# A change to a kernel

A Trainium2 kernel in raw Bass. Each change is traced through the code before it is run; then its result is given, and at the end why.

## The inputs

From the reference program:

~~~python
kernel_name = 'mk_perceiver_d2_seqx_r2_5acb4f'
~~~

The reference program's inputs, by name, type and shape:

~~~text
x: float32 [32, 32, 512]
ctx_1024: float32 [32, 257, 512]
L0_xattn_Wq: float32 [512, 512]
L0_xattn_bq: float32 [512]
L0_xattn_Wk: float32 [512, 512]
L0_xattn_bk: float32 [512]
L0_xattn_Wv: float32 [512, 512]
L0_xattn_bv: float32 [512]
L0_xattn_Wo: float32 [512, 512]
L0_xattn_bo: float32 [512]
L0_attn_Wq: float32 [512, 512]
L0_attn_Wk: float32 [512, 512]
L0_attn_Wv: float32 [512, 512]
L0_attn_gate_w: float32 [512, 512]
L0_attn_gate_b: float32 [512]
L0_attn_p_w: float32 [512, 512]
L0_attn_p_b: float32 [512]
L0_attn_out_w: float32 [512, 512]
L0_attn_out_b: float32 [512]
L0_attn_clock_w: float32 [512, 16]
L0_attn_clock_b: float32 [16]
L0_attn_ln1_g: float32 [512]
L0_attn_ln1_b: float32 [512]
L0_attn_ln2_g: float32 [512]
L0_attn_ln2_b: float32 [512]
L0_attn_mlp_w1: float32 [512, 2048]
L0_attn_mlp_b1: float32 [2048]
L0_attn_mlp_w2: float32 [2048, 512]
L0_attn_mlp_b2: float32 [512]
L0_ffn_Wg: float32 [512, 2048]
L0_ffn_bg: float32 [2048]
L0_ffn_Wu: float32 [512, 2048]
L0_ffn_bu: float32 [2048]
L0_ffn_Wd: float32 [2048, 512]
L0_ffn_bd: float32 [512]
L0_ffn_Wq: float32 [512, 512]
L0_ffn_keys: float32 [4, 64, 2, 64]
L0_ffn_down_embed: float32 [2048, 512]
L0_ffn_up_embed: float32 [2048, 512]
L1_xattn_ln_g: float32 [512]
L1_xattn_ln_b: float32 [512]
L1_xattn_Wq: float32 [512, 1024]
L1_xattn_Wkv: float32 [512, 2048]
L1_xattn_Wm: float32 [512, 1024]
L1_xattn_Wo: float32 [1024, 512]
L1_xattn_bo: float32 [512]
L1_attn_A: float32 [128]
L1_attn_Wb: float32 [512, 128]
L1_attn_bb: float32 [128]
L1_attn_Wc: float32 [128, 512]
L1_attn_bc: float32 [512]
L1_attn_Wd: float32 [512, 512]
L1_attn_bd: float32 [512]
L1_attn_Wdelta: float32 [512, 128]
L1_attn_bdelta: float32 [128]
L1_ffn_fast_b: float32 [16, 16]
L1_ffn_w_fc: float32 [2048, 512]
L1_ffn_w_proj: float32 [512, 2048]
L1_ffn_u: float32 [2048, 16]
L1_ffn_v: float32 [16, 512]
L1_ffn_gate: float32 []
~~~

## The kernel

This version passes the check below. Parts that the changes do not touch are left out, as marked.

~~~python
import numpy as np
import concourse.bass as bass
from concourse import mybir
from contextlib import ExitStack
B, L, D = 32, 32, 512
N = B * L
M = 257
KT_ = D // 128
TT = N // 128
C2 = N // 512
F = 2048
NQ = F // 512
TOPK = int(2 * np.log(L))
NKEYS, NEXP, PH = 64, 2048, 4
HD1, H1 = 64, 16
INNER = HD1 * H1
CT = 256
NCH, CB = N // CT, CT // L
# ... lines 19 to 25 stand in the diff
    tabs = {}
    tabs["ident"] = np.eye(128)
    l = np.arange(32)
    f = np.concatenate([np.arange(17), np.arange(1, 16)])
    ang = 2 * np.pi * np.outer(l, f) / 32
    base = np.where(np.arange(32)[None, :] < 17, np.cos(ang), np.sin(ang))
    tabs["dft"] = np.kron(np.eye(4), base)
    wf = np.where((f == 0) | (f == 16), 1.0, 2.0)
    tabs["corr"] = np.tile((base * wf[None, :]).T / (32 * 512), (4, 1))
    tabs["own_batch"] = (p[:, None] // 32 == np.arange(4)[None, :]) * 1.0
    tabs["head_sum"] = (p[:, None] // 32 == np.arange(44)[None, :] - 12) * 1.0
    rot = np.zeros((128, 128))
    for i in range(0, 128, 2):
        rot[i, i + 1] = -1.0
        rot[i + 1, i] = 1.0
    tabs["rot"] = rot.T
    fr = np.exp(-np.arange(16, dtype=np.float32) * np.float32(np.log(10000.0) / 16))
    th = (np.arange(32, dtype=np.float32)[None, :] * fr[:, None]).astype(np.float32)
    tabs["cos"] = np.cos(th)[(p % 32) // 2]
    tabs["sin"] = np.sin(th)[(p % 32) // 2]
    tabs["causal"] = np.where(p[:, None] % 32 <= np.arange(32)[None, :], 0.0, -2.0 ** 99)
    tabs["iota"] = np.tile(np.arange(64.0), (128, 1))
    tabs["rank"] = np.tile(np.arange(8.0) - 8.0, (128, 1))
    dc = np.zeros((128, 128))
    dc[0, ::32] = 32.0
    dc[32, ::32] = 32.0
    tabs["dc"] = dc
    ex = np.zeros((128, 512))
    for c in range(512):
        ex[c // 32::32, c] = 1.0
    tabs["expand"] = ex
    tabs["eps"] = np.full((128, 1), EPS)
    tabs["eps2"] = np.full((128, 1), EPS * EPS)
    tabs["one"] = np.full((128, 1), 1.0)
    return {k: v.astype(np.float32) for k, v in tabs.items()}
TABLES = constant_tables()
TABLE_AT, at = {}, 0
for _k, _v in TABLES.items():
    TABLE_AT[_k] = (at, _v.shape[1])
    at += _v.shape[1]
TABLE_COLS = at
COLUMNS = [("L0_xattn_bv", 4), ("L0_xattn_bo", 4), ("L0_attn_gate_b", 4), ("L0_attn_p_b", 4), ("L0_attn_out_b", 4),
           ("L0_attn_ln1_g", 4), ("L0_attn_ln1_b", 4), ("L0_attn_ln2_g", 4), ("L0_attn_ln2_b", 4),
           ("L0_attn_mlp_b1", 16), ("L0_attn_mlp_b2", 4), ("L0_ffn_bg", 16), ("L0_ffn_bu", 16), ("L0_ffn_bd", 4),
           ("L1_xattn_ln_g", 4), ("L1_xattn_ln_b", 4), ("L1_xattn_bo", 4), ("L1_attn_A", 1), ("L1_attn_bb", 1),
           ("L1_attn_bc", 4), ("L1_attn_bd", 4), ("L1_attn_bdelta", 1), ("clock_b", 1), ("gate", 1)]
COLUMN_AT, at = {}, 0
for _k, _n in COLUMNS:
    COLUMN_AT[_k] = at
    at += _n
COLUMN_COLS = at
def perceiver(nc, dram, out):
    f32 = mybir.dt.float32
    u32 = mybir.dt.uint32
    ACT = mybir.ActivationFunctionType
    ALU = mybir.AluOpType
    AX = mybir.AxisListType
    ctx = ExitStack()
    with ctx:
        def sb(name, shape, dt=f32):
            return ctx.enter_context(nc.sbuf_tensor(name, shape, dt))
        def sem(name):
            return ctx.enter_context(nc.semaphore(name))
        consts = sb("consts", [128, TABLE_COLS])
# ... lines 90 to 188 left out
        act_bank_full, act_bank_free = sem("act_bank_full"), sem("act_bank_free")
# ... lines 190 to 222 left out
        UA, UV = Units(banks[0:4]), Units(banks[4:8])
        loads, slot_of, load_no, uses = [], {}, {}, [0] * 6
        turn = [0]
        def plan(name, src, slots=None):
            if slots is None:
# ... lines 228 to 248 left out
        for j in range(NQ):
            for name, src in ((("b1", j), rows4("L0_attn_mlp_w1", 0, 512 * j)), (("b2", j), rows4("L0_attn_mlp_w2", 512 * j))):
# ... lines 251 to 315 left out
        stage_out = [R[:, 5152:5152 + 4096].rearrange("p (b o t) -> p b o t", b=PAIRS, o=4),
                     XNf.rearrange("p (b o t) -> p b o t", b=PAIRS, o=4)]
# ... lines 318 to 371 left out
        def normed(eng, l, c):
            eng.wait_ge(act_bank_free, UA.at[("feat", l, c, 3)] + 1)
# ... lines 374 to 383 left out
        def _(pe):
# ... lines 385 to 391 left out
            def open_act(key):
                u = UA.new(key)
                if u >= 4:
                    pe.wait_ge(act_bank_free, u - 3)
# ... lines 396 to 401 left out
            def on_act(key):
                pe.wait_ge(act_bank_free, UA.at[key] + 1)
# ... lines 404 to 415 left out
            def token_rows(l, c):
                for t in range(4 * c, 4 * c + 4):
                    b = open_dve(("lt", l, t)) if c else open_act(("lt", l, t))
# ... lines 419 to 421 left out
            def features(l, c, key="feat"):
                if c:
                    on_dve(("lt", l, 7))
                else:
                    on_act(("lt", l, 3))
# ... lines 427 to 680 left out
            def down(name, j, ready, first, then=None):
                for c in range(C2):
                    pe.wait_ge(ready, first + 8 * j + (4 * c + 4 if (name, j) == ("b2", 0) else 7 + c))
                    for o in range(4):
                        b = open_dve((name, j, c, o))
                        split_linear(b, (name, j), o, hid_high, hid_low, c).then_inc(dve_bank_full, 1)
                        if c == C2 - 1:
                            piece_used[piece_no[((name, j), o)]] = (dve_bank_full, UV.n)
                            if then is not None and o == 1:
                                on_dve((name, j, 0, 3))
                                token_rows(then, 0)
            for j in range(NQ):
                for o, c in b1_order(j):
                    b = open_act(("b1", j, o, c))
                    split_linear(b, ("b1", j), o, xn_high, xn_low, c, (j, o) == (0, 0)).then_inc(act_bank_full, 1)
                    if c == C2 - 1:
                        piece_used[piece_no[(("b1", j), o)]] = (act_bank_full, UA.n)
# ... lines 698 to 838 left out
            def out_rows(pr):
                on_dve(("pv", 2 * pr + 1))
                b = open_act(("ot", pr))
                for i in range(2):
                    for half in range(2):
                        last = nc.tensor.transpose(b[:, tl(2 * i + half)], RDx["aot"][:, i, tl(half)], tab("ident"))
                last.then_inc(act_bank_full, 1)
# ... lines 846 to 857 left out
            def weighted(bb):
                i = bb % 2
                on_dve(("ptail", bb // 2))
                b = open_dve(("pv", bb))
                def part(lhs, rhs, first, row, stop):
                    for g in range(4):
                        for c in range(4):
                            a = 128 * (4 * (g // 2) + c) + 64 * (g % 2)
                            last = mm(b[32 * c:32 * c + 32, 64 * g:64 * g + 64], lhs[:, 128 * g + 32 * c:128 * g + 32 * c + 32],
                                      rhs[:, a:a + 64], start=(first and g == 0), stop=stop, tile_position=(row, 32 * c),
                                      skip_group_check=True)
                    return last
                part(RD["pt"][:, 2 * i], RD["vt"][:, 2 * i], True, 0, False)
                part(RD["pt"][:, 2 * i + 1], RD["vt"][:, 2 * i + 1], False, 0, False)
                part(RDx["ptail"][64 * i:64 * i + 33, 0], RD["vtail"][64 * i:64 * i + 33, 0], False, 64 * i, True
                     ).then_inc(dve_bank_full, 1)
            pe.wait_ge(S["d_wlo"], 1)
            memory(0, range(4))
            pe.wait_ge(S["d_wlo"], 2)
            memory(0, range(4, 7))
            features(3, 1)
            memory(0, range(7, 8))
            pe.wait_ge(S["d_llo"], 1)
            for h in range(2):
                b = open_act(("mrow", h))
                for k in range(4):
                    for i, (c_, w_) in enumerate(((last_high, wmh), (last_low, wmh), (last_high, wml))):
                        last = mm(b[0:32, :], c_[:, k, :], w_[:, h, k, :], start=(k == 0 and i == 0), stop=(k == 3 and i == 2))
                last.then_inc(act_bank_full, 1)
            projections()
            memory(1, range(EARLY))
            def output(cc):
                for h in range(2):
                    weight(("dw", h))
                for o in range(4):
                    b = open_dve(("dw", cc, o))
                    for k in range(8):
                        last = mm(b[:, 0:CT], W(("dw", k // 4))[:, k % 4, tl(o)], OUT1[:, k, :], start=(k == 0), stop=(k == 7))
                    last.then_inc(dve_bank_full, 1)
            for pr in range(PAIRS):
                b0, b1 = 2 * pr, 2 * pr + 1
                def fill(*units):
                    if pr + 1 < PAIRS:
                        memory(pr + 1, [o for o in units if pr or o >= EARLY])
                on_dve(("mem", pr, 3))
                on_act(("mem", pr, OT1 - 1))
                pe.wait_ge(q_full[pr % 2], 16 * (pr // 2 + 1))
                pe.wait_ge(S["d_self"], pr + 1)
                attention_scores(b0)
                value_blocks(b0)
                fill(0, 1)
                if pr:
                    out_rows(pr - 1)
                value_blocks(b1)
                attention_scores(b1)
                fill(2, 3)
                for half in range(2):
                    b = open_dve(("vtail", pr, half))
                    for o in range(4):
                        last = nc.tensor.transpose(b[:, tl(o)], RD["tail"][:, 4 * half + o, :], tab("ident"))
                    last.then_inc(dve_bank_full, 1)
                if pr and pr % (CB // 2) == 0:
                    on_act(("ot", pr - 1))
                    output(pr // (CB // 2) - 1)
                prob_blocks(b0)
                fill(4)
                prob_blocks(b1)
                fill(5)
                if pr == PAIRS - 1:
                    token_rows(4, 0)
                prob_tail(pr)
# ... lines 929 to 936 stand in the diff
                free_after_dve(("dw", h))
            for g_, (w, half) in enumerate(GROUPS):
                released[(w, half)] = (S["d_plo"], 4 * (g_ + 1))
            for h in range(2):
                released[("dm", h)] = (stage_done, 4 * (stage[0] + 1))
            on_dve(("dw", NCH - 1, 3))
            token_rows(4, 1)
            end_stage()
            def scale_row(key, at_):
                pe.wait_ge(S["f_rs"], 1)
                b = open_dve(("rs", key))
                for o in range(4):
                    last = mm(b[:, tl(o)], SCALE["rs"][:, 0, at_ + o:at_ + o + 1].to_broadcast([128, 128]), tab("ident"),
                              start=True, stop=True)
                last.then_inc(dve_bank_full, 1)
            pe.wait_ge(S["e_wdb"], 16)
            for c in range(C2):
                if c:
                    features(4, c)
                normed(pe, 4, c)
                b = open_act(("dl", c))
                linear(b[:, :], e_delta_b, slice(0, 128), Y, ch(c)).then_inc(act_bank_full, 1)
                if not c:
                    scale_row("p", 16)
                    scale_row(0, 0)
            for c in range(C2):
                b = open_dve(("bb", c))
                linear(b[:, :], e_delta_b, slice(128, 256), Y, ch(c)).then_inc(dve_bank_full, 1)
            pe.wait_ge(S["e_wd"], 16)
            pe.wait_ge(in_small, 112)
            def ed_first(o, c):
                b = open_dve(("ed", o, c))
                linear(b[:, :], e_d, tl(o), Y, ch(c), more=True)
                return b
            def ed_then(b, o, c):
                mm(b[:, :], RE["wc"][:, 0, tl(o)], RE["hh"][:, 0, ch(c)], start=False, stop=True).then_inc(dve_bank_full, 1)
            four = [(i, c) for i in range(2) for c in range(C2)]
            opened = [ed_first(*oc) for oc in four]
            pe.wait_ge(S["e_hh"], 1)
            for b, oc in zip(opened, four):
                ed_then(b, *oc)
            scale_row(1, 4)
            for oc in ((2, 0), (3, 0), (2, 1), (3, 1)):
                b = ed_first(*oc)
                if oc == (2, 1):
                    on_dve(("ed", 3, 0))
                    token_rows(5, 0)
                ed_then(b, *oc)
            features(5, 0)
            on_dve(("ed", 3, 1))
            token_rows(5, 1)
            end_stage()
            def low_rank_in(c):
                on_act(("feat", 5, c, 3))
                pe.wait_ge(S["f_vlo"], 1)
                b = open_act(("z", c))
                for k in range(4):
                    for i, (v_, y_) in enumerate(((0, Yh), (0, Yl), (1, Yh))):
                        last = mm(b[0:16, :], v_parts[:, v_, k, :], y_[:, k, ch(c)], start=(k == 0 and i == 0), stop=(k == 3 and i == 2))
                last.then_inc(act_bank_full, 1)
            def low_rank_mix(c):
                on_act(("z", c))
                b = open_act(("z2", c))
# ... lines 1000 to 1002 left out
            def f_up_main(j, c, o):
                b = open_act(("ff", j, c, o))
                for k in range(4):
                    for part in (Yh, Yl):
                        mm(b[:, :], block_tern(("ff", j))[:, k, tl(o)], part[:, k, ch(c)], start=(k == 0 and part is Yh), stop=False)
# ... lines 1008 to 1018 left out
            def f_down(j, c):
                pe.wait_ge(S["f_tern"], BLOCKS.index(("fp", j)) + 1)
                pe.wait_ge(S["f_lo"], 8 * j + 4 * c + 4)
                for o in range(4):
                    b = open_dve(("fp", j, c, o))
                    for k in range(4):
                        for part in (Hh, Hl):
                            last = mm(b[:, :], block_tern(("fp", j))[:, k, tl(o)], part[:, k, ch(c)],
                                      start=(k == 0 and part is Hh), stop=(k == 3 and part is Hl))
# ... lines 1028 to 1056 left out
        def _(act):
# ... lines 1058 to 1063 left out
            def copy_out(dst, src):
                fn(dst, src, ACT.Copy).then_inc(act_bank_free, 1)
# ... lines 1066 to 1080 left out
            def features(l, c, dst=None, key="feat"):
                spec = LNS[l]
                for k in range(4):
                    b = unit((key, l, c, k))
                    x = (spec["dst"] if dst is None else dst)[:, k, ch(c)]
                    if spec["g"] and dst is None:
                        fn(x, b[:, :], ACT.Identity, scale=col(spec["g"], k), bias=col(spec["b"], k)).then_inc(act_bank_free, 1)
# ... lines 1088 to 1140 left out
            def gate_half(o, c):
                fn(gate_buf[o % 2][:, ch(c)], unit(("bg", o, c))[:, :], ACT.Identity, bias=col("L0_attn_gate_b", o)
                   ).then_inc(act_bank_free, 1)
            def power_half(o, c):
                b = unit(("bp", o, c))
                fn(p_buf[o % 2][:, ch(c)], b[:, :], ACT.Identity, bias=col("L0_attn_p_b", o)).then_inc(act_bank_free, 1)
            deviations(0, 1)
            for c in range(C2):
# ... lines 1149 to 1152 left out
                fn(RB["ck"][0:16, 0, ch(c)], b[0:16, :], ACT.Identity, bias=col("clock_b", 0, 16)).then_inc(act_bank_free, 1)
                gate_half(0, c)
            act.wait_ge(act_bank_free, UA.at[("clock", C2 - 1)] + 1)
# ... lines 1156 to 1160 left out
            def gates_in(o):
                if o < 2:
                    act.wait_ge(act_bank_free, UA.at[("bg", o, C2 - 1)] + 1)
# ... lines 1164 to 1182 left out
            def norm_roots(o):
                fn(norms, unit(("n", o))[:, 0:128], ACT.Sqrt).then_inc(act_bank_free, 1)
# ... lines 1185 to 1205 left out
            for o in range(4):
                if o < 3:
                    gates_exp(o + 1)
                for h in range(4):
                    b = unit(("s", o, h))
                    fn(RB["p"][:, h, :], b[:, 0:256], ACT.Exp, scale=32 ** -0.5).then_inc(act_bank_free, 1)
# ... lines 1212 to 1225 left out
            def normed_high(c, k):
                act.wait_ge(act_bank_free, UA.at[("feat", 1, c, k)] + 1)
                fn(xn_high[:, k, ch(c)], XN[:, k, ch(c)], ACT.Copy).then_inc(S["x_high"], 1)
            def inputs(c):
                for k in range(4):
                    b = unit(("feat", 1, c, k))
                    fn(XN[:, k, ch(c)], b[:, :], ACT.Identity, scale=col(LNS[1]["g"], k), bias=col(LNS[1]["b"], k)
                       ).then_inc(act_bank_free, 1)
# ... lines 1234 to 1245 left out
            for j in range(NQ):
                for i, (o, c) in enumerate(b1_order(j)):
                    n = 8 * j + i
                    b = unit(("b1", j, o, c))
                    if n >= 2:
                        act.wait_ge(S["h_low"], n - 1)
                    fn(hid_raw[:, n % 2], b[:, :], ACT.Gelu, bias=col("L0_attn_mlp_b1", 4 * j + o)).then_inc(act_bank_free, 1)
                    act.wait_ge(act_bank_free, UA.at[("b1", j, o, c)] + 1)
# ... lines 1254 to 1258 left out
                    if c == C2 - 1:
                        split_high(piece_no[(("b1", j), o)] + PIECES)
# ... lines 1261 to 1297 left out
            for j in range(NQ):
                for o in range(4):
                    for c in range(C2):
# ... lines 1301 to 1304 left out
                        fn(RC["s"][:, u % 4, :], b[:, :], ACT.Silu, bias=col("L0_ffn_bg", 4 * j + o)
                           ).then_inc(act_bank_free, 1)
# ... lines 1307 to 1321 left out
            def hidden(j, t):
                b = unit(("ce", j, t))
                fn(SJ[j % 3][:, t % 4, ch(t // 4)], b[:, :], ACT.Silu).then_inc(act_bank_free, 1)
# ... lines 1325 to 1365 left out
                        act.wait_ge(*dp_used[n - 4])
                    act.wait_ge(slot_full[slot_of[name]], 16 * load_no[name])
                    fn(dp_high[:, n % 4], W(name)[:, :, tl(n % 4)], ACT.Copy).then_inc(S["d_phi"], 1)
            def exponentials(bb):
                for g in range(4):
                    x = 4 * (bb % 2) + g
                    b = unit(("sc", bb, g))
                    act.wait_ge(S["d_max"], 2 * bb + g // 2 + 1)
                    if bb >= 2:
                        act.wait_ge(dve_bank_full, UV.at[("ptail", bb // 2 - 1)] + 1)
                    else:
                        act.wait_ge(S["d_zero"], 2)
                    fn(RDa["p"][:, g, 320 * (bb % 2):320 * (bb % 2) + 289], b[:, 0:289], ACT.Exp, bias=small[:, 16 + x:17 + x], scale=HD1 ** -0.5,
                       accum_out=small[:, 24 + x:25 + x]).then_inc(act_bank_free, 1)
            def out_rows(pr):
                b = unit(("ot", pr))
                at_ = 64 * (pr % (CB // 2))
                copy_out(OUT1[:, :, at_:at_ + 64].rearrange("p o (i q) -> p i o q", i=2),
                         b[:, :].rearrange("p (i o q) -> p i o q", i=2, o=8))
            deviations(3, 1)
            fn(dx_high[:, :, ch(0)], XN[:, :, ch(0)], ACT.Copy).then_inc(S["d_xhi"], 1)
            for n in range(4):
                d_piece_high(n)
            memory(0, (0, 1, 4, 5, 6))
            for c, more in ((1, (7,)),):
                features(3, c)
                normed(act, 3, c)
                fn(dx_high[:, :, ch(c)], XN[:, :, ch(c)], ACT.Copy).then_inc(S["d_xhi"], 1)
                memory(0, more)
            for h in range(2):
                copy_out(last_rows[0:32, ch(h)], unit(("mrow", h))[0:32, :])
            for g_, (w, half) in enumerate(GROUPS):
                if g_ >= 2:
                    act.wait_ge(spilled[g_ % 2], 16 * (g_ // 2))
                elif g_ == 1:
                    act.wait_ge(S["d_xlo"], C2)
                for c in range(C2):
                    for o in range(4):
                        copy_out(stage_out[g_ % 2][:, 8 * c:8 * c + 8, o, :],
                                 unit((w, half, o, c))[:, :].rearrange("p (b t) -> p b t", t=64))
                        if c == C2 - 1:
                            d_piece_high(4 * g_ + o + 4)
                        elif 4 * g_ + o == 1:
                            copy_out(RDm["m256"], unit("m256")[:, 0:256].rearrange("p (o b) -> p o b", o=8))
                if g_ == 0:
                    split_high(1)
            memory(1, [o for o in (0, 1, 4, 5, 6, 7) if o < EARLY])
            for pr in range(PAIRS):
                b0, b1 = 2 * pr, 2 * pr + 1
                def fill(*units):
                    if pr + 1 < PAIRS:
                        memory(pr + 1, [o for o in units if pr or o >= EARLY])
                exponentials(b0)
                fill(0, 1)
                if pr:
                    out_rows(pr - 1)
                exponentials(b1)
                fill(4, 5, 6, 7)
                if pr + 2 < PAIRS:
                    split_high(pr + 2)
                for n in (2 * pr, 2 * pr + 1):
                    act.wait_ge(sums_full[n % 2], 16 * (n // 2 + 1))
                    fn(sum_in[n % 2], sum_in[n % 2], ACT.Abs, accum_out=SCALE["sums"][:, n // 16, n % 16:n % 16 + 1]
# ... lines 1429 to 1436 stand in the diff
            warm()
            end_stage()
            deviations(4, 1)
            for c in range(C2):
                if c:
                    features(4, c)
                b = unit(("dl", c))
                fn(RE["z"][:, 0, ch(c)], b[:, :], ACT.Identity, bias=col("L1_attn_bdelta")).then_inc(act_bank_free, 1)
            act.wait_ge(act_bank_free, UA.at[("dl", C2 - 1)] + 1)
            log1pexp(RE["z"][:, 0, :], RE["t"][:, 0, :], S["e_sp"])
            def ternary(n):
                act.wait_ge(S["f_round"], n + 1)
                fn(block_tern(BLOCKS[n]), block_raw(BLOCKS[n]), ACT.Sign).then_inc(S["f_tern"], 1)
            ternary(0)
            ternary(1)
            act.wait_ge(S["e_cum"], 2)
            fn(RE["sh"], RE["sh"], ACT.Exp, scale=-1.0)
            fn(RE["z"][:, 0, :], RE["z"][:, 1, :], ACT.Exp).then_inc(S["e_exp"], 1)
            act.wait_ge(in_small, 112)
            fn(v_parts[:, 0], vT, ACT.Copy).then_inc(S["f_vhi"], 1)
            for n in range(2, 4):
                ternary(n)
            def inputs(c):
                for k in range(4):
                    fn(Yh[:, k, ch(c)], unit(("feat", 5, c, k))[:, :], ACT.Copy).then_inc(S["f_yhi"], 1)
            warm()
            deviations(5, 0)
            inputs(0)
            end_stage()
            def low_rank_mix(c):
                fn(Z2[:, ch(c)], unit(("z2", c))[0:LR, :], ACT.Copy, scale=col("gate", 0, LR)).then_inc(S["f_zhi"], 1)
            deviations(5, 1)
            copy_out(RF["z"][0:16, 0, ch(0)], unit(("z", 0))[0:16, :])
            low_rank_mix(0)
            act.wait_ge(act_bank_free, UA.at[("z2", 0)] + 1)
            def f_up(j, c, outs=range(4)):
                if j:
                    act.wait_ge(dve_bank_full, UV.at[("fp", j - 1, c, 3)] + 1)
                for o in outs:
                    n = 8 * j + 4 * c + o
                    b = unit(("ff", j, c, o))
                    if n >= 4:
                        act.wait_ge(S["f_lo"], n - 3)
                    fn(RF["r"][:, n % 4, :], b[:, :], ACT.Relu, scale=SCALE["s"][:, 0, 4 * j + o:4 * j + o + 1]
                       ).then_inc(act_bank_free, 1)
                    act.wait_ge(act_bank_free, UA.at[("ff", j, c, o)] + 1)
                    fn(Hh[:, o, ch(c)], RF["r"][:, n % 4, :], ACT.Square).then_inc(S["f_hi"], 1)
            f_up(0, 0, (0, 1, 2))
            inputs(1)
            act.wait_ge(act_bank_free, UA.at[("feat", 5, 1, 3)] + 1)
            f_up(0, 0, (3,))
            copy_out(RF["z"][0:16, 0, ch(1)], unit(("z", 1))[0:16, :])
            low_rank_mix(1)
            act.wait_ge(act_bank_free, UA.at[("z2", 1)] + 1)
            f_up(0, 1)
            ternary(4)
            f_up(1, 0)
            ternary(5)
            f_up(1, 1)
            ternary(6)
            ternary(7)
            for j in range(2, NQ):
                f_up(j, 0)
                f_up(j, 1)
            end_stage()
        @block.vector
        def _(dve):
            end_stage, step = common(dve, dve_step)
            v = nc.vector
            def unit(key):
                u = UV.at[key]
                dve.wait_ge(dve_bank_full, u + 1)
                return UV.banks[u % 4]
            def on_act(key):
                dve.wait_ge(act_bank_free, UA.at[key] + 1)
            def stored(key):
                dve.wait_ge(dve_bank_free, UV.at[key] + 1)
            def row_bank(l, t):
                if t >= 4:
                    return unit(("lt", l, t))
                u = UA.at[("lt", l, t)]
                dve.wait_ge(act_bank_full, u + 1)
                return UA.banks[u % 4]
            def statistics(l, c):
                tiles = range(4 * c, 4 * c + 4)
                for t in tiles:
                    last = v.bn_stats(NS["st"][:, t, :], row_bank(l, t)[:, :])
                step(last)
# ... lines 1525 to 1531 stand in the diff
                std, std1 = NS["std"][:, 0, tiles], NS["std1"][:, 0, tiles]
                if spec["plain"]:
                    step(v.reciprocal(std1, std1))
                    v.tensor_tensor(NS["ratio"][:, 0, tiles], std, std1, ALU.mult)
                step(v.reciprocal(std, std))
# ... lines 1537 to 1542 stand in the diff
            def add_to_stream(key, o, c, bias=None):
                b = unit(key)
                x = XT[:, o, ch(c)]
                if bias is None:
                    v.tensor_tensor(x, b[:, :], x, ALU.add).then_inc(dve_bank_free, 1)
                else:
                    v.scalar_tensor_tensor(x, b[:, :], bias, x, ALU.add, ALU.add).then_inc(dve_bank_free, 1)
            def split_low(n):
                if n < len(pieces):
                    name, o = pieces[n]
                    dve.wait_ge(S["w_high"], n + 1)
                    v.tensor_tensor(piece_low[:, n % PIECES], W(name)[:, :, tl(o)], piece_high[:, n % PIECES].bitcast(f32),
                                    ALU.subtract).then_inc(S["w_low"], 1)
            def down(name, bias, j, then=None):
                for c in range(C2):
                    for o in range(4):
                        if then is not None and (o, c) == (2, 1):
                            standardise(then, 0)
                        add_to_stream((name, j, c, o), o, c, col(bias, o) if j == 0 else None)
                        if c == C2 - 1:
                            split_low(piece_no[((name, j), o)] + PIECES)
                            if then is not None and o == 1:
                                statistics(then, 0)
            def first_weight_low(i):
                dve.wait_ge(S["a_whi"], i + 1)
                v.tensor_tensor(first_low[:, i], W(("aq", "ak", "av", "ao")[i]), first_high_of(i).bitcast(f32), ALU.subtract
                                ).then_inc(S["a_wlo"], 1)
            for t in range(TT):
                dve.wait_ge(S["a_khi"], t + 1)
                b = UA.banks[UA.at[("ldk", t)] % 4]
                v.tensor_tensor(lk_low[:, :, tl(t)], b[:, :].rearrange("p (k n) -> p k n", k=4), lk_high[:, :, tl(t)].bitcast(f32),
                                ALU.subtract).then_inc(act_bank_free, 1)
            dve.wait_ge(in_xtm, 16)
            for t in range(TT):
                last = v.bn_stats(RA["st"][:, t, :], xtm[:, t, :])
            step(last)
            for t in range(TT):
                last = v.bn_aggr(RA["mv"][:, t, :], RA["st"][:, t, :])
            last.then_inc(a_var, 1)
            dve.wait_ge(a_std, 1)
            step(v.reciprocal(small[:, 0:8], small[:, 0:8]))
            for t in range(TT):
                v.tensor_scalar(xtm[:, t, :], xtm[:, t, :], RA["mv"][:, t, 0:1], small[:, t:t + 1], ALU.subtract, ALU.mult
                                ).then_inc(xn_tile, 1)
            dve.wait_ge(S["a_bhi"], 1)
            v.tensor_tensor(bias_parts[32:33], bias_raw[32:33], bias_parts[32:33].bitcast(f32), ALU.subtract).then_inc(S["a_blo"], 1)
            first_weight_low(0)
            for t in range(TT):
                dve.wait_ge(S["a_qhi"], t + 1)
                b = UV.banks[UV.at[("ldq", t)] % 4]
                v.tensor_tensor(lq_low[:, :, tl(t)], b[:, :].rearrange("p (k n) -> p k n", k=4), lq_high[:, :, tl(t)].bitcast(f32),
                                ALU.subtract).then_inc(dve_bank_free, 1)
                if t == 2:
                    first_weight_low(1)
            for t in range(TT):
                on_act(("qf", t))
                b = unit(("kf", t))
                v.tensor_tensor_reduce(out=RA["qs"][:, t % 2, :], in0=RA["qs"][:, t % 2, :], in1=b[:, :], scale=1.0, scalar=0.0,
                                       op0=ALU.mult, op1=ALU.add, accum_out=RA["C"][:, 0, t:t + 1]).then_inc(dve_bank_free, 1)
                if t in (1, 2):
                    dve.wait_ge(S["a_chi"], t)
                    v.tensor_tensor(y_low[:, :, ch(t - 1)], ctxT32[:, :, ch(t - 1)], ctx_high[:, :, ch(t - 1)].bitcast(f32), ALU.subtract
                                    ).then_inc(S["a_clo"], 1)
                elif t in (3, 4):
# ... lines 1607 to 1630 left out
            for c in range(C2):
                for k in range(4):
                    dve.wait_ge(S["a_ahi"], 4 * c + k + 1)
                    b = UA.banks[UA.at[("agg", c, k)] % 4]
                    v.scalar_tensor_tensor(lk_low[:, k, ch(c)], b[:, :], col("L0_xattn_bv", k), lk_high[:, k, ch(c)].bitcast(f32),
                                           ALU.add, ALU.subtract).then_inc(act_bank_free, 1)
            dve.wait_ge(in_xT, 16)
            for c in range(C2):
                for o in range(4):
                    if (o, c) == (2, 1):
                        standardise(0, 0)
# ... lines 1642 to 1747 left out
            for c in range(C2):
                for o in range(4):
                    if (o, c) == (2, 1):
                        standardise(1, 0)
# ... lines 1752 to 1767 left out
            standardise(1, 1)
            split_low(3)
            step(v.tensor_tensor(XT[:, :, 0:512], XT[:, :, 0:512], Y[:, :, 0:512], ALU.add))
            for j in range(NQ):
                for i, (o, c) in enumerate(b1_order(j)):
# ... lines 1773 to 1781 left out
                    if c == C2 - 1:
                        split_low(piece_no[(("b1", j), o)] + PIECES)
# ... lines 1784 to 1943 left out
            standardise(3, 0)
# ... lines 1945 to 1959 left out
                                    ALU.subtract).then_inc(S["d_plo"], 1)
            def values(bb):
                for blk in range(2):
                    for half in range(2):
                        b = unit(("vt", bb, blk, half))
                        v.tensor_copy(RD["vt"][:, 2 * (bb % 2) + blk, 512 * half:512 * half + 512], b[:, :]).then_inc(dve_bank_free, 1)
            def maxima(bb):
                for half in range(2):
                    x = 16 + 4 * (bb % 2) + 2 * half
                    for par in range(2):
                        u = UA.at[("sc", bb, 2 * half + par)]
                        dve.wait_ge(act_bank_full, u + 1)
                        last = v.reduce_max(small[:, x + par:x + par + 1], UA.banks[u % 4][:, 0:289], AX.X)
                    step(last)
                    v.tensor_scalar(small[:, x:x + 2], small[:, x:x + 2], -HD1 ** -0.5, None, ALU.mult).then_inc(S["d_max"], 1)
            def memory(pr):
                for o in (2, 3):
                    b = unit(("mem", pr, o))
                    if pr == 1:
                        dve.wait_ge(spilled[0], 16 * len(GROUPS) // 2)
                    v.tensor_copy(kts[pr % 2][:, o, :, 0:256], b[:, :].rearrange("p (i m) -> p i m", i=2)).then_inc(dve_bank_free, 1)
            def weighted(bb):
                b, i = unit(("pv", bb)), bb % 2
                v.tensor_tensor(RDx["aot"][:, i, :].rearrange("p (g d) -> p g d", g=4),
                                b[:, 0:256].rearrange("p (g d) -> p g d", g=4),
                                small[:, 24 + 4 * i:28 + 4 * i].unsqueeze(2).to_broadcast([128, 4, 64]), ALU.mult
                                ).then_inc(dve_bank_free, 1)
            def output(cc):
                for o in range(4):
                    x = XT[:, o, cs(cc)]
                    v.scalar_tensor_tensor(x, unit(("dw", cc, o))[:, 0:CT], col("L1_xattn_bo", o), x, ALU.add, ALU.add
                                           ).then_inc(dve_bank_free, 1)
            second_half(3)
            for n in range(4):
                d_piece_low(n)
            memory(0)
            for c in range(C2):
                dve.wait_ge(S["d_xhi"], c + 1)
                v.tensor_tensor(dx_low[:, :, ch(c)], XN[:, :, ch(c)], dx_high[:, :, ch(c)].bitcast(f32), ALU.subtract
                                ).then_inc(S["d_xlo"], 1)
            for n in range(4, 4 * len(GROUPS)):
                d_piece_low(n)
                if n == 7:
                    split_low(1)
            memory(1)
            for pr in range(PAIRS):
                b0, b1 = 2 * pr, 2 * pr + 1
                maxima(b0)
                values(b0)
                values(b1)
                maxima(b1)
                if pr and pr + 1 < PAIRS:
                    memory(pr + 1)
                for half in range(2):
                    v.tensor_copy(RD["vtail"][:, 0, 512 * half:512 * half + 512], unit(("vtail", pr, half))[:, :]
                                  ).then_inc(dve_bank_free, 1)
                if pr and pr % (CB // 2) == 0:
                    output(pr // (CB // 2) - 1)
                for bb in (b0, b1):
                    for blk in range(2):
                        v.tensor_copy(RD["pt"][:, 2 * (bb % 2) + blk, :], unit(("prT", bb, blk))[:, :]).then_inc(dve_bank_free, 1)
                v.tensor_copy(RDx["ptail"][:, 0, :], unit(("ptail", pr))[:, :]).then_inc(dve_bank_free, 1)
                if pr + 2 < PAIRS:
# ... lines 2023 to 2035 stand in the diff
            step(v.tensor_reduce(SCALE["total"][:, 0, :], sums[:, 1, :].rearrange("p (o k) -> p o k", k=4), AX.X, ALU.add))
            v.tensor_scalar(sc[:, 0:16], sums[:, 0, :], 1.0 / D, 1e-5, ALU.mult, ALU.max)
            step(v.tensor_scalar(sc[:, 16:20], SCALE["total"][:, 0, :], 1.0 / F, 1e-5, ALU.mult, ALU.max))
            v.reciprocal(rs, sc).then_inc(S["f_rs"], 1)
            end_stage()
            def rounded(n, row, after=None):
                w = block_raw(BLOCKS[n])
                dve.wait_ge(raw_full[n], 16)
                step(v.tensor_tensor(w, w, row.unsqueeze(1).to_broadcast([128, 4, 512]), ALU.mult))
                if after is not None:
                    after()
                v.tensor_scalar(w, w, 1.5 * 2.0 ** 23, -1.5 * 2.0 ** 23, ALU.add, ALU.add).then_inc(S["f_round"], 1)
            def rounded_up(n, j):
                row = unit(("rs", j))
                def factors():
                    at_ = slice(512 * j, 512 * j + 512)
                    dve.wait_ge(in_small, 112)
                    v.tensor_tensor(u_row[0:LR], u_raw[0:LR, at_], row[0:LR, :], ALU.mult).then_inc(dve_bank_free, 1)
                    stored(("rs", j))
                    step(v.tensor_copy(UT[:, at_], u_row[0:LR]))
                    step(v.tensor_tensor(UT[64:LR, at_], u_row[64:LR], UT[64:LR, at_].bitcast(f32), ALU.subtract))
                rounded(n, row[:, :], factors)
            second_half(4)
            v.tensor_copy(proj_row, unit(("rs", "p"))[:, :]).then_inc(dve_bank_free, 1)
            stored(("rs", "p"))
            reset = RE["reset"]
            step(v.memset(reset, 1.0))
            step(v.memset(reset[:, 0, :].rearrange("p (b l) -> p b l", l=L)[:, :, 0:1], 0.0))
            dve.wait_ge(S["e_a"], 1)
            step(v.scalar_tensor_tensor(small[:, 35:36], col("L1_attn_A"), 0.0, small[:, 34:35], ALU.max, ALU.add))
            step(v.tensor_scalar(small[:, 35:36], small[:, 35:36], -1.0, None, ALU.mult))
            step(v.tensor_tensor(small[:, 36:40], cols[:, COLUMN_AT["L1_attn_bc"]:COLUMN_AT["L1_attn_bc"] + 4],
                                 cols[:, COLUMN_AT["L1_attn_bd"]:COLUMN_AT["L1_attn_bd"] + 4], ALU.add))
            rounded(0, proj_row)
            rounded_up(1, 0)
            dve.wait_ge(S["e_sp"], 1)
            dl, bbar, cum, tt = RE["dl"][:, 0, :], RE["bb"][:, 0, :], RE["z"][:, 1, :], RE["t"][:, 1, :]
            step(v.scalar_tensor_tensor(dl, RE["z"][:, 0, :], 0.0, RE["t"][:, 0, :], ALU.max, ALU.add))
            for c in range(C2):
                b = unit(("bb", c))
                v.scalar_tensor_tensor(bbar[:, ch(c)], b[:, :], col("L1_attn_bb"), dl[:, ch(c)], ALU.add, ALU.mult
                                       ).then_inc(dve_bank_free, 1)
            step(v.tensor_scalar(tt, dl, small[:, 35:36], None, ALU.mult))
            step(v.tensor_tensor_scan(cum, reset[:, 0, :], tt, 0.0, ALU.mult, ALU.add))
            v.tensor_scalar(cum, cum, -20.0, 20.0, ALU.max, ALU.min).then_inc(S["e_cum"], 1)
            dve.wait_ge(S["e_cum"], 1)
            v.memset(RE["sh"][:, :, 0:1], 0.0)
            v.tensor_copy(RE["sh"][:, :, 1:L], cum.rearrange("p (b l) -> p b l", l=L)[:, :, 0:L - 1]).then_inc(S["e_cum"], 1)
            dve.wait_ge(S["e_exp"], 1)
            dve.wait_ge(dve_bank_free, UV.at[("bb", C2 - 1)] + 1)
            step(v.tensor_tensor(bbar, bbar, RE["sh"].rearrange("p b l -> p (b l)"), ALU.mult))
            step(v.tensor_tensor_scan(tt, reset[:, 0, :], bbar, 0.0, ALU.mult, ALU.add))
            v.tensor_tensor(RE["hh"][:, 0, :], tt, RE["z"][:, 0, :], ALU.mult).then_inc(S["e_hh"], 1)
            for o, c in ((0, 0), (0, 1), (1, 0), (1, 1)):
                add_to_stream(("ed", o, c), o, c, small[:, 36 + o:37 + o])
            dve.wait_ge(S["f_vhi"], 1)
            v.tensor_tensor(v_parts[:, 1], vT, v_parts[:, 0].bitcast(f32), ALU.subtract).then_inc(S["f_vlo"], 1)
            rounded_up(2, 1)
            for o, c in ((2, 0), (3, 0)):
                add_to_stream(("ed", o, c), o, c, small[:, 36 + o:37 + o])
            rounded(3, proj_row)
            statistics(5, 0)
            add_to_stream(("ed", 2, 1), 2, 1, small[:, 38:39])
            standardise(5, 0)
            add_to_stream(("ed", 3, 1), 3, 1, small[:, 39:40])
            def inputs_low(c):
                if c:
                    on_act(("ff", 0, 0, 2))
                for k in range(4):
                    dve.wait_ge(S["f_yhi"], 4 * c + k + 1)
                    b = UA.banks[UA.at[("feat", 5, c, k)] % 4]
                    v.tensor_tensor(Yl[:, k, ch(c)], b[:, :], Yh[:, k, ch(c)].bitcast(f32), ALU.subtract).then_inc(act_bank_free, 1)
# ... lines 2108 to 2110 left out
            def low_rank(c):
                dve.wait_ge(S["f_zhi"], c + 1)
                v.scalar_tensor_tensor(Z2[32:48, ch(c)], UA.banks[UA.at[("z2", c)] % 4][32:48, :],
                                       cols[32:48, COLUMN_AT["gate"]:COLUMN_AT["gate"] + 1], Z2[32:48, ch(c)].bitcast(f32),
                                       ALU.mult, ALU.subtract).then_inc(act_bank_free, 1)
# ... lines 2116 to 2145 left out
        def _(pool):
# ... lines 2147 to 2164 left out
            pool.wait_ge(act_bank_free, UA.at["m256"] + 1)
            for pr in range(PAIRS):
# ... lines 2167 to 2187 left out
        def _(sp):
# ... lines 2189 to 2268 left out
            for g_, name in enumerate(GROUPS):
                load(at_ + g_)
                w, half = name
                sp.wait_ge(act_bank_free, UA.at[(w, half, 3, C2 - 1)] + 1)
# ... lines 2273 to 2290 left out
            for pr in range(PAIRS):
                if pr + 2 < PAIRS:
                    sp.wait_ge(S["d_clo"], pr + 2)
                    load_ct(pr + 2, ct)
                if pr + 1 < PAIRS:
# ... lines 2296 to 2298 left out
            sp.wait_ge(act_bank_full, UA.at[("mem", PAIRS - 1, OT1 - 1)] + 1)
            sp.wait_ge(dve_bank_full, UV.at[("mem", PAIRS - 1, 3)] + 1)
# ... lines 2301 to 2367 left out
def kernel(**inputs):
# ... lines 2369 to 2375 left out
    dram["spill"] = nc.dram_tensor("spill", (len(GROUPS), PAIRS, 128, 256), f32).ap()
# ... lines 2377 to 2380 left out
~~~

## The check

Each version is built for the chip and then run in the instruction-level simulator with its race detector on. The run must end, and the outputs must be finite and agree with the reference within bounds. A version can fail by a data race, a semaphore race, a deadlock, NaN or inf, wrong values, a read of memory that it has not written, or a refusal by the build. The simulator fills memory that was never written with NaN and refuses most reads of bytes that still belong to an earlier tile. The race detector takes semaphore waits and drains, with what follows from them, as order. Queue order serves between TensorE's matmuls and transposes, except in the row-tile case below; on another engine it does not order a compute instruction's write after an earlier compute instruction's read, whatever the distance. It also counts as data races, when nothing orders them, two engines on one PSUM bank and 32-partition quadrant, reads included; two matmuls from different row tiles of one tiling mode into one bank and quadrant; and two Pool instructions in which different Q7 cores both read or both write the same 16 partitions, the cores being counted from each operand's start partition. A wait on an engine's compute instruction covers its earlier compute instructions. Most reads of SBUF or PSUM bytes last written under another tensor's name are refused, padding included.

## Change 1, to the kernel above

~~~diff
--- before.py
+++ after.py
@@ -19,7 +19,7 @@
 OT1 = INNER // 128
 PAIRS = B // 2
 GROUPS = [(w, half) for w in ("dk", "dv", "dq") for half in range(2)]
-EARLY = 4
+EARLY = 6
 EPS = 1e-5
 def constant_tables():
     p = np.arange(128)
@@ -929,8 +929,8 @@
                 fill(6, 7)
                 weighted(b0)
                 weighted(b1)
+            out_rows(PAIRS - 1)
             features(4, 0)
-            out_rows(PAIRS - 1)
             on_act(("ot", PAIRS - 1))
             output(NCH - 1)
             for h in range(2):
@@ -1429,8 +1429,8 @@
                        ).then_inc(S["f_abs"], 1)
             warm()
             deviations(4, 0)
+            out_rows(PAIRS - 1)
             features(4, 0)
-            out_rows(PAIRS - 1)
             step(fn(small[:, 32:33], col("L1_attn_A"), ACT.Abs))
             step(fn(small[:, 33:34], small[:, 32:33], ACT.Exp, scale=-1.0))
             fn(small[:, 34:35], small[:, 33:34], ACT.Ln, bias=tab("one")).then_inc(S["e_a"], 1)
@@ -1525,7 +1525,7 @@
                 for t in tiles:
                     last = v.bn_aggr(NS["mv"][:, t, :], NS["st"][:, t, :])
                 last.then_inc(n_var, 1)
-            def standardise(l, c):
+            def standardise(l, c, between=None):
                 spec = LNS[l]
                 tiles = slice(4 * c, 4 * c + 4)
                 dve.wait_ge(n_std, 2 * l + c + 1)
@@ -1537,6 +1537,8 @@
                 for t in range(4 * c, 4 * c + 4):
                     v.tensor_scalar(spec["z"](t), row_bank(l, t)[:, :], NS["mv"][:, t, 0:1],
                                     NS["std"][:, 0, t:t + 1], ALU.subtract, ALU.mult).then_inc(dve_bank_free if c else act_bank_free, 1)
+                    if between is not None and t == 4 * c:
+                        between()
             def second_half(l):
                 statistics(l, 1)
                 standardise(l, 1)
@@ -2023,13 +2025,15 @@
                     split_low(pr + 2)
                 elif pr == PAIRS - 1:
                     statistics(4, 0)
-                    standardise(4, 0)
                 on_act(("sc", b1, 3))
                 if pr:
                     dve.wait_ge(act_bank_full, UA.at[("ot", pr - 1)] + 1)
                 step(v.reciprocal(small[:, 24:32], small[:, 24:32]))
                 weighted(b0)
-                weighted(b1)
+                if pr == PAIRS - 1:
+                    standardise(4, 0, lambda: weighted(b1))
+                else:
+                    weighted(b1)
             output(NCH - 1)
             dve.wait_ge(S["f_abs"], 2 * PAIRS)
             sums, sc, rs = SCALE["sums"], SCALE["s"][:, 0, :], SCALE["rs"][:, 0, :]
~~~

### Trace

1. Hunks in order.
- `EARLY = 6`: which `("mem", 1, o)` units are issued before the pair loop; ACT banks for o in 0, 1, 4 to 7, DVE banks for 2, 3; `kts[1]`.
- PE tail: `out_rows(PAIRS - 1)` goes ahead of `features(4, 0)`; renumbers `("ot", 15)` and `("feat", 4, 0, k)` in `UA`.
- ACT tail: the same exchange.
- `standardise` gains `between`, called after tile t = 4c.
- The DVE tail of the last pair: `standardise(4, 0)` moves from before `weighted(b0)` to after it, with `weighted(b1)` between tile 0 and tile 1. It touches `act_bank_free`, `dve_bank_free`, `small` and `RDx["aot"]`.

2. Does `EARLY` keep unit order aligned? PE runs `memory(1, range(6))`, giving ACT units 0, 1, 4, 5 and DVE units 2, 3. ACT runs `[o for o in (0, 1, 4, 5, 6, 7) if o < EARLY]`, giving 0, 1, 4, 5; DVE `memory(1)` takes 2, 3. At pr = 0 the filter `o >= EARLY` leaves only PE `fill(6, 7)` and ACT's 6, 7, after both score blocks on each side. At pr = 1 and up `pr` is true and all eight go as before; at pr = 15 none do. The orders agree. The bodies of PE's and ACT's `memory` are left out, so their own waits cannot be traced; no printed line objects.

3. Do PE and ACT still agree at the tail? PE opens `lt 0..3` (before `prob_tail`), then `ot 15`, then the `feat` units. ACT runs `deviations(4, 0)`, `out_rows(15)`, `features(4, 0)`. Same order. DVE-bank order stays `pv 30`, `pv 31`, `dw`.

4. Is there a cycle? DVE does `statistics(4, 0)`, `weighted(b0)`, then waits `n_std`. ACT reaches `deviations(4, 0)` without needing `weighted(b1)` or `ot 15`. DVE then frees `lt 0`, runs `weighted(b1)` (its bank comes from PE's earlier `weighted`), and continues to tiles 1 to 3. PE's `out_rows` waits `on_dve(("pv", 31))`, then `open_act` waits for the first `lt` release. All are reachable. No deadlock.

5. Is the early `ot` bank safe? Let `lt 0` have index U. The banks are U, U+1, U+2, U+3 mod 4, and `ot` has index U+4, in `lt 0`'s bank. Its wait is `pe.wait_ge(act_bank_free, u - 3)` = U+1. Only `lt 0` can supply that, since `ot` cannot release before it is filled. This closes.

6. What may increment `act_bank_free` next? DVE tiles 1, 2, 3 each add one through `.then_inc(dve_bank_free if c else act_bank_free, 1)`. ACT's `copy_out` in `out_rows` adds one too: `fn(dst, src, ACT.Copy).then_inc(act_bank_free, 1)`. Is ACT's increment ordered after tiles 1 to 3? Its chain is `lt 0` release, `weighted(b1)` with `dve_bank_free`, PE `on_dve(("pv", 31))`, transposes, `act_bank_full`, ACT copy. On DVE `weighted(b1)` stands before tile 1, and a wait on it covers only earlier instructions. Nothing in the chain waits on tiles 1 to 3. The ACT and DVE increments are concurrent.

7. Who waits on the mixed count? PE `features(4, 0)` begins with `on_act(("lt", 4, 3))`, that is, `act_bank_free >= U+4`. The intended suppliers are tiles 0, 1, 2, 3. But tile 0, `ot`, tile 1 and tile 2 also make U+4. Then PE would read the `z` rows of tile 3 before they are written. The opens have the same fault: `feat 0` has index U+5 and waits for U+2, which tile 0 plus `ot` meets while `lt 1`'s bank is still being read.

8. Did the old order exclude this? There, PE ran `features(4, 0)` before `out_rows`, so `ot`'s release by ACT followed PE's wait for all four tiles. Earlier ACT releases are fenced from DVE by `dve.wait_ge(n_std, 2 * l + c + 1)`, whose increment ACT gives after its loop. The exchange plus the interleaving removes that order.

9. Could a later wait repair it? PE's `on_act(("ot", 15))` stands after `features(4, 0)` and asks for U+5, which is too late. No other wait between `weighted(b1)` and ACT's copy covers tiles 1 to 3.

10. Remaining places. `step(v.reciprocal(small[:, 24:32], ...))` still precedes both `weighted` calls. `RDx["aot"]` still sees the `ot 14` wait. For other callers `between=None` leaves `standardise` alone.

11. Ranking. The ambiguous supply of `act_bank_free` at U+4 exists by construction, whatever the timing; the premature read of tile 3's rows, or overwrite of an `lt` bank, follows only from it and only if `ot` arrives early. The forecast is a semaphore race: ACT's `ot` release and DVE's `lt 1..3` releases can meet the same wait.

Verdict before the run: it fails with a semaphore race (chance of passing: 6 in 100).

### Result

The version failed with a semaphore race.

~~~text
SemaphoreRace: PE (I-11875) waits for semaphore $101 act_bank_free >= 568, which can be met by DVE (I-19902) (incremented it to 566), DVE (I-19904) (incremented it to 567), DVE (I-19906) (incremented it to 568) and also by DVE (I-19902) (incremented it to 566), DVE (I-19904) (incremented it to 567), Activation (I-16074) (incremented it to 569): on hardware the wait may pass after either.
~~~

## Trying a fix

Steps 6 and 7 found it: PE's `act_bank_free >= 568` is `on_act(("lt", 4, 3))`, DVE's 566 to 568 are tiles 1 to 3, Activation's 569 is the unordered `("ot", 15)` release. An ACT wait before that copy keeps PE's early transposes.

~~~diff
--- before.py
+++ after.py
@@ -1430,4 +1430,5 @@
             warm()
             deviations(4, 0)
+            act.wait_ge(act_bank_free, UA.at[("lt", 4, 3)] + 1)
             out_rows(PAIRS - 1)
             features(4, 0)
~~~

Before its `ot` release ACT has only U releases behind it, so its wait for U+4 needs all four DVE tiles. The release then follows every increment counted by PE's waits up to 568. DVE needs only `("pv", 31)` between tiles, which PE fills before `out_rows`, so no cycle appears. The remaining risk is a hidden fault in left-out parts, such as buffer aliases; it looks small. Chance of passing: 90 in 100.

The patched version passed the check.

The pass confirms that the added wait orders ACT's `ot` release behind all four tiles and that nothing in the left-out parts fails the check; it was not run on a chip. It cures the fault and gives up only the overlap of ACT's copy with tiles 1 to 3. `on_act(("lt", 4, 3))` ahead of PE's last `out_rows` would serve too, holding the transposes as well. That the named wait is `on_act(("lt", 4, 3))` is likely, not certain: the open of `feat 2` also asks for 568. The two sets of increments are the same for either.

## Why change 1 failed

The deciding rule is the one the message applies: two different sets of increments must not be able to meet one wait.

Before the change two orders protected this count. PE ran `features(4, 0)` before `out_rows`, and `standardise(4, 0)` came before both `weighted` calls, so tile 3 preceded the copy.

Results on a chip could be wrong too (not run): the Trainium skill's architecture page says engines synchronise only through semaphores, so PE could read tile 3's rows unwritten.

The trace in hindsight. Steps 6 and 7 decided it.

Step 7 is false in "which tile 0 plus `ot` meets while `lt 1`'s bank is still being read". `on_act(("lt", l, 3))` at U+4 comes first, and even with `ot` it needs tiles 0 to 2, so `lt 1` is released. The exposed bank is `lt 3`'s, taken by `feat 2`: index U+7, wait U+4. The patched version closes that hazard as well.

Step 8's `n_std` increment and step 4's claim about `deviations` rested on left-out lines, as did PE's and ACT's `memory` bodies in step 2. The patched version's pass settles the doubt over `EARLY = 6` for the simulator.

To carry over. When a reorder lets two engines increment one semaphore, check that no wait on it can be met by an increment that it does not count in place of one that it does. Such an increment must be ordered after the wait, or after the increments that the wait counts.
